# A change to a kernel

A Trainium2 kernel in raw Bass. Each change is traced through the code before it is run; then its result is given, and at the end why.

## The inputs

From the reference program:

~~~python
kernel_name = 'mk_adj_resnorm_d1_adj_256_44df92'
_drawn_inputs = setup_inputs
def setup_inputs(seed: int = 0):
    np.random.seed(seed)
    _w = jnp.asarray
    def _rec_inputs():
        import jax
        import jax.numpy as jnp
        _gk = jax.random.key(seed)
        x = -0.0005146 + 1 * jax.random.normal(jax.random.fold_in(_gk, 1), (8, 2048, 256), jnp.float32)
        _w = (1.0 + jnp.arange(2048, dtype=jnp.float32)) ** -0.5
        _w = _w / _w.mean()
        _pij = jnp.clip(0.015625 * _w[:, None] * _w[None, :], 0.0, 1.0)
        _a = jax.random.uniform(jax.random.fold_in(_gk, 2), (8, 2048, 2048)) < _pij
        adj = _a.astype(jnp.int32)
        return x, adj
    x, adj = _rec_inputs()
    def _L0_gnn_setup():
        import jax, jax.numpy as jnp
        import numpy as np
        B, N, C, OUT, S = (4, 2048, 256, 256, 25)
        DENSITY = 0.008
        key = jax.random.key(seed)
        kA, kX, kW = jax.random.split(key, 3)
        A = jax.random.bernoulli(kA, DENSITY, (B, N, N)).astype(jnp.int32)
        X = jax.random.normal(kX, (B, N, C), dtype=jnp.float32)
        W = jax.random.normal(kW, (2 * C, OUT), dtype=jnp.float32) * np.float32(1.0 / np.sqrt(2 * C))
        b = jnp.zeros((OUT,), dtype=jnp.float32)
        return {'A': A, 'X': X, 'W': W, 'b': b}
    _L0_gnn_all = _L0_gnn_setup()
    _L0_gnn_in = {k: v for k, v in _L0_gnn_all.items() if k in ('W', 'b', )}
    del _L0_gnn_all
    return {
        "x": x,
        "adj": adj,
        "L0_gnn_W": _L0_gnn_in["W"],
        "L0_gnn_b": _L0_gnn_in["b"],
    }
def setup_inputs(seed=0):
    import zlib
    import numpy as np
    out = dict(_drawn_inputs(seed))
    spreads = {'L0_gnn_b': (0.0, 0.1)}
    factors = {}
    for name, (base, spread) in spreads.items():
        noise = np.random.default_rng([zlib.crc32(name.encode()), seed]).standard_normal(out[name].shape)
        drawn = base * np.exp(spread * noise) if base else spread * noise
        out[name] = jnp.asarray(drawn.astype(out[name].dtype))
    for name, factor in factors.items():
        out[name] = (out[name] * factor).astype(out[name].dtype)
    return out
~~~

## The kernel

This version passes the check below.

~~~python
from contextlib import ExitStack
import concourse.bass as bass
from concourse import mybir
P = 128
S = 25
WINDOW = (2, 3, 4, 4, 5, 5, 6, 6)
LOW = len(WINDOW)
LOW_A = 5
FAR = S - LOW
WORD = 8
TOP = 32
WORDS_KEPT = S + 1
CAND = WORDS_KEPT * WORD
SELF = 1024.0
PARTS = 3
BANK = 512
EPS = 1e-5
SHARE = 8
BIG = 3.4028234663852886e38
ALU = mybir.AluOpType
ACT = mybir.ActivationFunctionType
AX = mybir.AxisListType
BF16 = mybir.dt.bfloat16
F16 = mybir.dt.float16
F32 = mybir.dt.float32
I32 = mybir.dt.int32
def build(nc, x, adj, w, bias, out):
    B, N, C = x.shape
    OUT = w.shape[1]
    TILES = B * N // P
    PAIRS = TILES // 2
    PER_GRAPH = N // P
    PPG = PER_GRAPH // 2
    CHUNKS = N // P
    NW = N // WORD
    WPC = P // WORD
    CT = C // P
    KT = w.shape[0] // P
    WIN = max(WINDOW)
    HOTS = sum(WINDOW)
    HOT_AT = [sum(WINDOW[:q]) for q in range(LOW)]
    OFF = N + WORD
    assert TILES % 2 == 0 and PER_GRAPH % 2 == 0 and KT == 2 * CT
    assert LOW == 8 and 2 * LOW <= S
    assert CT == 2 and LOW_A <= LOW - 2 and LOW % 2 == 0
    assert 1 < WIN and WIN * P < SELF and 2 * WIN * P <= N and N <= 2 * SELF
    x_rows = x.rearrange("b n c -> (b n) c")
    x_tiles = x.rearrange("b (t p) c -> (b t) p c", p=P)
    x_heads = x[:, 0:WIN * P, :].rearrange("b (c p) f -> b p c f", p=P)
    adj_tiles = adj.rearrange("b (t p) m -> (b t) p m", p=P)
    out_tiles = out.rearrange("b (t p) c -> (b t) p c", p=P)
    with ExitStack() as ctx:
        def sb(name, shape, dt):
            return ctx.enter_context(nc.sbuf_tensor(name, shape, dt))
        def ps(name, shape, dt):
            return ctx.enter_context(nc.psum_tensor(name, shape, dt))
        def sem(name):
            return ctx.enter_context(nc.semaphore(name))
        ident_b = sb("ident_b", [P, P], BF16)
        ident_f = sb("ident_f", [P, P], F32)
        ones_b = sb("ones_b", [P, P], BF16)
        before_b = sb("before_b", [P, P], BF16)
        pack_f = sb("pack_f", [P, WPC], F32)
        pack_tmp = sb("pack_tmp", [P, WPC, WORD], F32)
        pack = sb("pack", [P, WPC], BF16)
        word_rank = sb("word_rank", [1, 2, NW], BF16)
        one_b = sb("one_b", [1, P], BF16)
        bit_of = sb("bit_of", [P, WORDS_KEPT, WORD], I32)
        behind = sb("behind", [P, WORDS_KEPT, WORD], F32)
        row_base = sb("row_base", [P, PAIRS], F32)
        edge = sb("edge", [P, LOW], F32)
        ones_row = sb("ones_row", [1, P], F32)
        ones_col = sb("ones_col", [P, 1], F32)
        w_sb = sb("w_sb", [P, KT, OUT], F32)
        b_row = sb("b_row", [1, OUT], F32)
        eps_col = sb("eps_col", [P, 1], F32)
        adj_sb = sb("adj_sb", [P, 2, N], I32)
        x_sb = sb("x_sb", [P, 2, C], F32)
        sign = sb("sign", [P, 2, N], BF16)
        mask_t = sb("mask_t", [P, 2, N], BF16)
        rank = sb("rank", [P, 2, WIN * P], F16)
        hot = sb("hot", [P, 2, HOTS * P], BF16)
        got = sb("got", [P, 2, FAR + 1, C], F32)
        index = sb("index", [P, 2, FAR], I32)
        index_low = sb("index_low", [P, 2, LOW], I32)
        flag = sb("flag", [1, 2], I32)
        low = sb("low", [P, 2], F32)
        high = sb("high", [P, 2], F32)
        agg = sb("agg", [P, 2, C], F32)
        h_t = sb("h_t", [P, 2, KT * P], F32)
        y = sb("y", [P, 2, OUT], F32)
        total = sb("total", [P, 2], F32)
        minus_mean = sb("minus_mean", [P, 2], F32)
        squares = sb("squares", [P, OUT], F32)
        spread = sb("spread", [P, 2], F32)
        std = sb("std", [P, 2], F32)
        rstd = sb("rstd", [P, 2], F32)
        shift = sb("shift", [P, 2], F32)
        result = sb("result", [P, 2, OUT], F32)
        got_low = sb("got_low", [P, LOW, C], F32)
        x_rest = sb("x_rest", [P, WIN, C], F32)
        parts_next = sb("parts_next", [P, WIN, PARTS, C], BF16)
        parts = sb("parts", [P, WIN, PARTS, C], BF16)
        numbered = sb("numbered", [P, NW], F32)
        key = sb("key", [P, NW], F32)
        word_top = sb("word_top", [P, TOP], F32)
        word_int = sb("word_int", [P, WORDS_KEPT], I32)
        word_at = sb("word_at", [P, WORDS_KEPT], I32)
        bits_on = sb("bits_on", [P, WORDS_KEPT, WORD], I32)
        score = sb("score", [P, WORDS_KEPT, WORD], F32)
        cand = sb("cand", [P, CAND], F32)
        top = sb("top", [P, TOP], F32)
        first = sb("first", [P, 1], F32)
        spare = sb("spare", [P, FAR], F32)
        empty_low = sb("empty_low", [P, LOW], F32)
        fill = sb("fill", [P, FAR], F32)
        chosen = sb("chosen", [P, FAR], F32)
        outside = sb("outside", [P, LOW], F32)
        over = sb("over", [P, LOW], F32)
        all_max = sb("all_max", [P, C], F32)
        turned_ps = ps("turned_ps", [P, N], BF16)
        rank_ps = turned_ps[:].bitcast(F32)
        flag_ps = rank_ps[0:1, WIN * P:WIN * P + LOW]
        bits_ps = ps("bits_ps", [P, 2, NW], F32)
        low_ps = ps("low_ps", [P, LOW, C], F32)
        at_ps = low_ps[:, LOW - 1, :]
        xt_ps = low_ps[:, LOW - 2, :]
        layer_ps = ps("layer_ps", [P, BANK], F32)
        const_pool = sem("const_pool")
        const_vec = sem("const_vec")
        weights_in = sem("weights_in")
        adj_in = [sem(f"adj_in{i}") for i in range(2)]
        x_in = [sem(f"x_in{i}") for i in range(2)]
        sign_ready = sem("sign_ready")
        turned = sem("turned")
        mask_ready = sem("mask_ready")
        ranks_in_ps = sem("ranks_in_ps")
        rank_ready = sem("rank_ready")
        bits_ready = sem("bits_ready")
        numbered_ready = sem("numbered_ready")
        bits_used = sem("bits_used")
        hot_ready = sem("hot_ready")
        index_ready = sem("index_ready")
        over_ready = sem("over_ready")
        flag_in_ps = sem("flag_in_ps")
        flag_ready = sem("flag_ready")
        far_begun = sem("far_begun")
        low_begun = sem("low_begun")
        flag_known = sem("flag_known")
        flag_seen = sem("flag_seen")
        gathered = [sem(f"gathered{i}") for i in range(2)]
        low_gathered = sem("low_gathered")
        low_settled = sem("low_settled")
        got_used = sem("got_used")
        low_ready = sem("low_ready")
        low_used = sem("low_used")
        agg_ready = sem("agg_ready")
        xt_ready = sem("xt_ready")
        xt_moved = sem("xt_moved")
        at_ready = sem("at_ready")
        at_moved = sem("at_moved")
        layer_ready = sem("layer_ready")
        y_ready = sem("y_ready")
        mean_ready = sem("mean_ready")
        spread_ready = sem("spread_ready")
        std_ready = sem("std_ready")
        rstd_ready = sem("rstd_ready")
        shift_ready = sem("shift_ready")
        result_ready = sem("result_ready")
        stored = [sem(f"stored{i}") for i in range(2)]
        split_in = sem("split_in")
        part_ready = sem("part_ready")
        rest_ready = sem("rest_ready")
        parts_placed = sem("parts_placed")
        vec = sem("vec")
        CONST_FILLS = 13 + WORD + LOW
        CONST_POOL = CONST_FILLS + 4 + WORD
        block = ctx.enter_context(nc.Block())
        @block.sync
        def _(sp):
            def load_adj(t, i):
                sp.dma_start(adj_sb[:, i, :], adj_tiles[t]).then_inc(adj_in[i], 16)
            def load_x(t, i):
                sp.dma_start(x_sb[:, i, :], x_tiles[t]).then_inc(x_in[i], 16)
            def load_split(g):
                sp.dma_start(x_rest[:], x_heads[g]).then_inc(split_in, 16)
            def store(t, i):
                sp.dma_start(out_tiles[t], result[:, i, :]).then_inc(stored[i], 16)
            def step(j, i, adj=True, features=True):
                if adj:
                    sp.wait_ge(sign_ready, 2 * j + i + 2)
                    load_adj(2 * j + (i + 3), 1 - i)
                if features:
                    sp.wait_ge(y_ready, 2 * j + i)
                    load_x(2 * j + (i + 1), 1 - i)
                sp.wait_ge(result_ready, 2 * j + i)
                store(2 * j + (i - 1), 1 - i)
            load_adj(0, 0)
            load_adj(1, 1)
            load_split(0)
            load_x(0, 0)
            load_x(1, 1)
            sp.dma_start(w_sb[:], w.rearrange("(k p) o -> p k o", p=P)).then_inc(weights_in, 16)
            sp.dma_start(b_row[:], bias.rearrange("(a o) -> a o", a=1)).then_inc(weights_in, 16)
            for i in range(2):
                sp.wait_ge(sign_ready, i + 1)
                load_adj(2 + i, i)
            sp.wait_ge(sign_ready, 3)
            load_adj(4, 0)
            sp.wait_ge(y_ready, 1)
            load_x(2, 0)
            sp.wait_ge(result_ready, 1)
            store(0, 0)
            with sp.Fori(1, PAIRS - 2) as j:
                with sp.If(j % PPG == PPG - 2):
                    sp.wait_ge(part_ready, PARTS * ((j + 2) // PPG))
                    load_split((j + 2) // PPG)
                step(j, 0)
                step(j, 1)
            step(PAIRS - 2, 0)
            step(PAIRS - 2, 1, adj=False)
            step(PAIRS - 1, 0, adj=False)
            step(PAIRS - 1, 1, adj=False, features=False)
            sp.wait_ge(result_ready, TILES)
            store(TILES - 1, 1)
            for i in range(2):
                sp.wait_ge(stored[i], 16 * PAIRS)
        @block.gpsimd
        def _(pool):
            pool.memset(ident_b[:], 0.0).then_inc(const_pool, 1)
            pool.memset(ident_f[:], 0.0).then_inc(const_pool, 1)
            pool.memset(pack_tmp[:], 0.0).then_inc(const_pool, 1)
            pool.memset(ones_row[:], 1.0).then_inc(const_pool, 1)
            pool.memset(ones_col[:], 1.0).then_inc(const_pool, 1)
            pool.memset(ones_b[:], 1.0).then_inc(const_pool, 1)
            pool.memset(before_b[:], 1.0).then_inc(const_pool, 1)
            pool.memset(eps_col[:], EPS).then_inc(const_pool, 1)
            pool.memset(one_b[:], 1.0).then_inc(const_pool, 1)
            pool.memset(word_rank[:, 0, :], 0.0).then_inc(const_pool, 1)
            pool.iota(word_rank[:, 1, :], pattern=[[-256, NW]], base=256 * NW, channel_multiplier=0,
                      allow_small_or_imprecise_dtypes=True).then_inc(const_pool, 1)
            pool.iota(behind[:], pattern=[[0, WORDS_KEPT], [-1, WORD]], base=WORD, channel_multiplier=0,
                      allow_small_or_imprecise_dtypes=True).then_inc(const_pool, 1)
            pool.iota(row_base[:].rearrange("p (b h) -> p b h", b=B), pattern=[[N, B], [0, PPG]],
                      base=OFF, channel_multiplier=0,
                      allow_small_or_imprecise_dtypes=True).then_inc(const_pool, 1)
            for c in range(WORD):
                pool.memset(bit_of[:, :, c], 1 << (WORD - 1 - c)).then_inc(const_pool, 1)
            for q in range(LOW):
                pool.memset(edge[:, q:q + 1], float(OFF - WINDOW[q] * P)).then_inc(const_pool, 1)
            pool.wait_ge(const_pool, CONST_FILLS)
            for m in (ident_b, ident_f):
                pool.affine_select(out=m[:], in_=m[:], compare_op=ALU.not_equal, fill=1.0, base=0,
                                   pattern=[[-1, P]], channel_multiplier=1).then_inc(const_pool, 1)
            pool.affine_select(out=before_b[:], in_=before_b[:], compare_op=ALU.is_gt, fill=0.0, base=0,
                               pattern=[[1, P]], channel_multiplier=-1).then_inc(const_pool, 1)
            for c in range(WORD):
                pool.affine_select(out=pack_tmp[:, :, c], in_=pack_tmp[:, :, c], compare_op=ALU.not_equal,
                                   fill=float(1 << (WORD - 1 - c)), base=-c, pattern=[[-WORD, WPC]],
                                   channel_multiplier=1).then_inc(const_pool, 1)
            pool.wait_ge(const_pool, CONST_POOL - 1)
            pool.affine_select(out=before_b[:], in_=before_b[:], compare_op=ALU.not_equal, fill=SELF, base=0,
                               pattern=[[-1, P]], channel_multiplier=1).then_inc(const_pool, 1)
            def gather(out, at, done):
                pool.indirect_dma_start(
                    out=out, out_offset=None, in_=x_rows,
                    in_offset=bass.IndirectOffsetOnAxis(ap=at, axis=0)).then_inc(done, 16)
            def step(j, i, used_before=True, reduced_before=True):
                pool.wait_ge(index_ready, 2 * j + i + 1)
                if used_before:
                    pool.wait_ge(got_used, 2 * j + i - 1)
                pool.sem_inc(far_begun, 1)
                for s in range(FAR):
                    gather(got[:, i, s, :], index[:, i, s:s + 1], gathered[i])
                pool.wait_ge(flag_ready, 2 * j + i + 1)
                pool.sem_inc(flag_known, 1)
                overflow = pool.value_load(flag[0:1, i:i + 1])
                with pool.If(overflow != 0):
                    if reduced_before:
                        pool.wait_ge(agg_ready, 2 * j + i)
                    pool.sem_inc(low_begun, 1)
                    for q in range(LOW):
                        gather(got_low[:, q, :], index_low[:, i, q:q + 1], low_gathered)
                    pool.drain()
                pool.sem_inc(low_settled, 1)
            step(0, 0, used_before=False, reduced_before=False)
            step(0, 1, used_before=False)
            with pool.Fori(1, PAIRS) as j:
                step(j, 0)
                step(j, 1)
        @block.scalar
        def _(act):
            def make_mask(j, i):
                act.wait_ge(adj_in[i], 16 * (j + 1))
                act.activation(sign[:, i, :], adj_sb[:, i, :], ACT.Sign).then_inc(sign_ready, 1)
            def move_mask(j, i):
                act.wait_ge(turned, 2 * j + i + 1)
                act.activation(mask_t[:, i, :], turned_ps[:], ACT.Square).then_inc(mask_ready, 1)
            def move_rank(j, i):
                act.wait_ge(ranks_in_ps, 2 * j + i + 1)
                act.activation(rank[:, i, :], rank_ps[:, 0:WIN * P], ACT.Copy).then_inc(rank_ready, 1)
            def move_numbered(j, i):
                act.wait_ge(bits_ready, 2 * j + i + 1)
                act.activation(numbered[:], bits_ps[:, 1, :], ACT.Copy).then_inc(numbered_ready, 1)
            def move_x(j, i):
                act.wait_ge(xt_ready, 2 * j + i + 1)
                act.activation(h_t[:, i, 0:C], xt_ps, ACT.Copy).then_inc(xt_moved, 1)
            def move_agg(j, i):
                act.wait_ge(at_ready, 2 * j + i + 1)
                act.activation(h_t[:, i, C:2 * C], at_ps, ACT.Copy).then_inc(at_moved, 1)
            def finish(j, i, stored_before=True):
                at = slice(i, i + 1)
                act.wait_ge(y_ready, 2 * j + i + 1)
                act.activation(minus_mean[:, at], total[:, at], ACT.Copy, scale=-1.0 / OUT).then_inc(mean_ready, 1)
                act.wait_ge(mean_ready, 2 * j + i + 1)
                act.activation(squares[:], y[:, i, :], ACT.Square, bias=minus_mean[:, at],
                               accum_out=spread[:, at]).then_inc(spread_ready, 1)
                act.wait_ge(spread_ready, 2 * j + i + 1)
                act.activation(std[:, at], spread[:, at], ACT.Sqrt, bias=eps_col[:],
                               scale=1.0 / OUT).then_inc(std_ready, 1)
                act.wait_ge(rstd_ready, 2 * j + i + 1)
                act.activation(shift[:, at], minus_mean[:, at], ACT.Copy, scale=rstd[:, at]).then_inc(shift_ready, 1)
                if stored_before:
                    act.wait_ge(stored[i], 16 * j)
                act.wait_ge(shift_ready, 2 * j + i + 1)
                act.activation(result[:, i, :], y[:, i, :], ACT.Identity, bias=shift[:, at],
                               scale=rstd[:, at]).then_inc(result_ready, 1)
            def make_part(g, n, placed_before=True):
                if n == 0:
                    act.wait_ge(split_in, 16 * (g + 1))
                    if placed_before:
                        act.wait_ge(parts_placed, g)
                else:
                    act.wait_ge(rest_ready, (PARTS - 1) * g + n)
                act.activation(parts_next[:, :, n, :], x_rest[:], ACT.Copy).then_inc(part_ready, 1)
            act.wait_ge(const_pool, CONST_FILLS)
            for i in range(2):
                make_mask(0, i)
                move_mask(0, i)
                move_rank(0, i)
                move_numbered(0, i)
            make_mask(1, 0)
            for n in range(PARTS):
                make_part(0, n, placed_before=False)
            def step(j, i, first=False, last=False, stored_before=True, near=None):
                move_x(j, i)
                if not last:
                    move_mask(j + 1, i)
                if not first:
                    finish(j - 1 + i, 1 - i, stored_before)
                if not last:
                    move_rank(j + 1, i)
                if near is not None:
                    with act.If(near):
                        make_part((j + 2) // PPG, 1 + i)
                if not (last or i == 1 and isinstance(j, int) and j == PAIRS - 2):
                    make_mask(j + 1 + i, 1 - i)
                if not last:
                    move_numbered(j + 1, i)
                move_agg(j, i)
            step(0, 0, first=True)
            step(0, 1, stored_before=False)
            step(1, 0, stored_before=False)
            step(1, 1)
            with act.Fori(2, PAIRS - 2) as j:
                with act.If(j % PPG == PPG - 2):
                    make_part((j + 2) // PPG, 0)
                step(j, 0, near=(j % PPG == PPG - 2))
                step(j, 1, near=(j % PPG == PPG - 2))
            step(PAIRS - 2, 0)
            step(PAIRS - 2, 1)
            step(PAIRS - 1, 0, last=True)
            step(PAIRS - 1, 1, last=True)
            finish(PAIRS - 1, 1)
        @block.tensor
        def _(pe):
            def turn_mask(j, i, chunks=range(CHUNKS), flag_before=True):
                if chunks[0] == 0:
                    pe.wait_ge(sign_ready, 2 * j + i + 1)
                    if flag_before:
                        pe.wait_ge(flag_ready, 2 * j + i - 1)
                for c in chunks:
                    mm = pe.transpose(turned_ps[:, c * P:(c + 1) * P], sign[:, i, c * P:(c + 1) * P], ident_b[:])
                if chunks[-1] == CHUNKS - 1:
                    mm.then_inc(turned, 1)
            def count(j, i, first=False):
                pe.wait_ge(mask_ready, 2 * j + i + 1)
                for a in range(0, WIN, BANK // P):
                    b = min(a + BANK // P, WIN)
                    pe.matmul(rank_ps[:, a * P:b * P], before_b[:], mask_t[:, i, a * P:b * P],
                              start=True, stop=False, skip_group_check=True)
                    for c in range(b - 1):
                        to = max(a, c + 1)
                        mm = pe.matmul(rank_ps[:, to * P:b * P].rearrange("p (c r) -> p c r", r=P), ones_b[:],
                                       mask_t[:, i, None, c * P:(c + 1) * P].to_broadcast([P, b - to, P]),
                                       start=False, stop=(c == b - 2), skip_group_check=True)
                mm.then_inc(ranks_in_ps, 1)
                if not first:
                    pe.wait_ge(bits_used, 2 * j + i)
                pe.matmul(bits_ps[:], one_b[:], word_rank[:], start=True, stop=False, skip_group_check=True)
                for c in range(CHUNKS):
                    mm = pe.matmul(bits_ps[:, :, c * WPC:(c + 1) * WPC], mask_t[:, i, c * P:(c + 1) * P],
                                   pack[:, None, :].to_broadcast([P, 2, WPC]), start=False, stop=(c == CHUNKS - 1),
                                   skip_group_check=True)
                mm.then_inc(bits_ready, 1)
            def turn_x(j, i):
                pe.wait_ge(x_in[i], 16 * (j + 1))
                for c in range(CT):
                    mm = pe.transpose(xt_ps[:, c * P:(c + 1) * P], x_sb[:, i, c * P:(c + 1) * P], ident_f[:])
                mm.then_inc(xt_ready, 1)
            def fetch(i, q):
                for c in range(WINDOW[q]):
                    at = (HOT_AT[q] + c) * P
                    for n in range(PARTS):
                        mm = pe.matmul(low_ps[:, q, :], hot[:, i, at:at + P], parts[:, c, n, :],
                                       start=(c == 0 and n == 0), stop=(c == WINDOW[q] - 1 and n == PARTS - 1),
                                       skip_group_check=True)
                return mm
            def fetch_a(j, i, g, first=False):
                pe.wait_ge(hot_ready, 2 * j + i + 1)
                pe.wait_ge(parts_placed, g + 1)
                if not first:
                    pe.wait_ge(low_used, 2 * j + i)
                for q in range(LOW_A):
                    fetch(i, q)
            def fetch_b(j, i):
                for q in range(LOW_A, LOW):
                    if q == LOW - 2:
                        pe.wait_ge(xt_moved, 2 * j + i + 1)
                    mm = fetch(i, q)
                mm.then_inc(low_ready, 1)
            def sum_over(j, i, ranks=None):
                pe.wait_ge(over_ready, 2 * j + i + 1)
                if ranks is not None:
                    pe.wait_ge(rank_ready, ranks)
                pe.matmul(flag_ps, ones_col[:], over[:], start=True, stop=True,
                          skip_group_check=True).then_inc(flag_in_ps, 1)
            def layer_x(j, i, first=False):
                if not first:
                    pe.wait_ge(y_ready, 2 * j + i)
                pe.wait_ge(xt_moved, 2 * j + i + 1)
                pe.matmul(layer_ps[:, 0:OUT], ones_row[:], b_row[:], start=True, stop=False)
                for k in range(CT):
                    pe.matmul(layer_ps[:, 0:OUT], h_t[:, i, k * P:(k + 1) * P], w_sb[:, k, :],
                              start=False, stop=False)
            def layer_agg(j, i, mask=None):
                pe.wait_ge(agg_ready, 2 * j + i + 1)
                for c in range(CT):
                    mm = pe.transpose(at_ps[:, c * P:(c + 1) * P], agg[:, i, c * P:(c + 1) * P], ident_f[:])
                mm.then_inc(at_ready, 1)
                if mask:
                    mask(range(SHARE))
                pe.wait_ge(at_moved, 2 * j + i + 1)
                for k in range(CT, KT):
                    mm = pe.matmul(layer_ps[:, 0:OUT], h_t[:, i, k * P:(k + 1) * P], w_sb[:, k, :],
                                   start=False, stop=(k == KT - 1))
                mm.then_inc(layer_ready, 1)
            def step(j, i, g, first=False, last=False):
                fetch_b(j, i)
                if not last:
                    count(j + 1, i)
                layer_x(j, i, first)
                if not (last and i == 1):
                    sum_over(j + i, 1 - i, ranks=None if last else 2 * j + i + 3)
                    fetch_a(j + i, 1 - i, g)
                if last or isinstance(j, int) and j == PAIRS - 2 and i == 1:
                    layer_agg(j, i)
                else:
                    layer_agg(j, i, lambda chunks: turn_mask(j + 1 + i, 1 - i, chunks))
                    turn_mask(j + 1 + i, 1 - i, range(SHARE, CHUNKS))
                if not (last and i == 1):
                    turn_x(j + i, 1 - i)
            pe.wait_ge(const_pool, CONST_POOL)
            pe.wait_ge(const_vec, 2)
            turn_mask(0, 0, flag_before=False)
            count(0, 0, first=True)
            pe.wait_ge(rank_ready, 1)
            turn_mask(0, 1, flag_before=False)
            count(0, 1)
            sum_over(0, 0, ranks=2)
            fetch_a(0, 0, 0, first=True)
            pe.wait_ge(weights_in, 32)
            turn_mask(1, 0)
            turn_x(0, 0)
            step(0, 0, 0, first=True)
            step(0, 1, 0)
            with pe.Fori(1, PAIRS - 2) as j:
                step(j, 0, j // PPG)
                step(j, 1, (j + 1) // PPG)
            step(PAIRS - 2, 0, B - 1)
            step(PAIRS - 2, 1, B - 1)
            step(PAIRS - 1, 0, B - 1, last=True)
            step(PAIRS - 1, 1, B - 1, last=True)
        @block.vector
        def _(dve):
            marks = [0]
            def mark(ins):
                ins.then_inc(vec, 1)
                marks[0] += 1
                return marks[0]
            def after(mark):
                dve.wait_ge(vec, mark)
            def restart():
                after(marks[0])
                dve.sem_clear(vec)
                marks[0] = 0
            def find(j, i, flag_before=True, done=None):
                def one_hot(q):
                    return dve.tensor_scalar(hot[:, i, HOT_AT[q] * P:(HOT_AT[q] + WINDOW[q]) * P],
                                             rank[:, i, 0:WINDOW[q] * P], SELF + q, None, ALU.is_equal)
                dve.wait_ge(numbered_ready, 2 * j + i + 1)
                m = mark(dve.scalar_tensor_tensor(key[:], bits_ps[:, 0, :], 512.0 * NW, numbered[:], ALU.mult,
                                                  ALU.min))
                dve.engine_nop().then_inc(bits_used, 1)
                if flag_before:
                    dve.wait_ge(flag_in_ps, 2 * j + i)
                    dve.tensor_reduce(flag[:, 1 - i:2 - i], flag_ps, AX.X, ALU.max).then_inc(flag_ready, 1)
                after(m)
                m = mark(dve.max(word_top[:, 0:8], key[:]))
                dve.wait_ge(rank_ready, 2 * j + i + 1)
                one_hot(0)
                after(m)
                m = mark(dve.match_replace(key[:], word_top[:, 0:8], key[:], 0.0))
                one_hot(1)
                after(m)
                m = mark(dve.max(word_top[:, 8:16], key[:]))
                one_hot(2)
                after(m)
                m = mark(dve.match_replace(key[:], word_top[:, 8:16], key[:], 0.0))
                one_hot(3)
                after(m)
                m = mark(dve.max(word_top[:, 16:24], key[:]))
                one_hot(4)
                after(m)
                m = mark(dve.match_replace(key[:], word_top[:, 16:24], key[:], 0.0))
                one_hot(5)
                after(m)
                m = mark(dve.max(word_top[:, 24:32], key[:]))
                one_hot(6)
                after(m)
                m = mark(dve.tensor_copy(word_int[:], word_top[:, 0:WORDS_KEPT]))
                one_hot(7).then_inc(hot_ready, 1)
                if done:
                    residual(*done)
                after(m)
                m = mark(dve.tensor_scalar(word_at[:], word_int[:], 8, 3, ALU.logical_shift_right,
                                           ALU.logical_shift_left))
                dve.tensor_tensor(bits_on[:], word_int[:, :, None].to_broadcast([P, WORDS_KEPT, WORD]),
                                  bit_of[:], ALU.bitwise_and)
                after(m)
                m = mark(dve.tensor_tensor(score[:], word_at[:, :, None].to_broadcast([P, WORDS_KEPT, WORD]),
                                           behind[:], ALU.add))
                after(m)
                m = mark(dve.scalar_tensor_tensor(cand[:], bits_on[:].rearrange("p a b -> p (a b)"), 0.0,
                                                  score[:].rearrange("p a b -> p (a b)"), ALU.is_gt, ALU.mult))
                for r in range(0, TOP, 8):
                    within = cand[:, 0:min((r + 8) * WORD, CAND)]
                    after(m)
                    m = mark(dve.max(top[:, r:r + 8], within))
                    if r + 8 < TOP:
                        after(m)
                        m = mark(dve.match_replace(within, top[:, r:r + 8], within, 0.0))
                n = mark(dve.tensor_scalar_max(first[:], top[:, 0:1], float(WORD + 1)))
                if done:
                    invert(*done)
                m = mark(dve.tensor_tensor(outside[:], top[:, 0:LOW], edge[:], ALU.is_le))
                after(n)
                n = mark(dve.tensor_scalar(empty_low[:], top[:, 0:LOW], 0.0, first[:], ALU.is_equal, ALU.mult))
                dve.tensor_copy(spare[:, 0:FAR - LOW], first[:].to_broadcast([P, FAR - LOW]))
                after(n)
                n = mark(dve.tensor_tensor(spare[:, FAR - LOW:FAR], empty_low[:], top[:, 0:LOW], ALU.add))
                after(m)
                dve.tensor_tensor(over[:], outside[:], top[:, S - LOW:S], ALU.mult).then_inc(over_ready, 1)
                after(n)
                n = mark(dve.scalar_tensor_tensor(fill[:], top[:, LOW:S], 0.0, spare[:], ALU.is_equal, ALU.mult))
                base = row_base[:, bass.ds(j, 1)]
                dve.tensor_scalar(index_low[:, i, :], spare[:, FAR - LOW:FAR], -1.0, base, ALU.mult, ALU.add)
                after(n)
                n = mark(dve.tensor_tensor(chosen[:], fill[:], top[:, LOW:S], ALU.add))
                dve.tensor_scalar(low[:, i:i + 1], top[:, S:S + 1], 0.0, -BIG, ALU.is_gt, ALU.mult)
                after(n)
                dve.tensor_scalar(index[:, i, :], chosen[:], -1.0, base, ALU.mult, ALU.add).then_inc(index_ready, 1)
                dve.tensor_scalar(high[:, i:i + 1], top[:, 0:1], 0.0, BIG, ALU.is_gt, ALU.mult)
            def reduce(j, i, near=None):
                dve.wait_ge(flag_ready, 2 * j + i + 1)
                dve.sem_inc(flag_seen, 1)
                overflow = dve.value_load(flag[0:1, i:i + 1])
                with dve.If(overflow != 0):
                    dve.wait_ge(low_settled, 2 * j + i + 1)
                    dve.wait_ge(low_ready, 2 * j + i + 1)
                    dve.tensor_reduce(got[:, i, FAR, :], got_low[:].rearrange("p q c -> p c q"), AX.X,
                                      ALU.max).then_inc(low_used, 1)
                with dve.If(overflow == 0):
                    dve.wait_ge(low_ready, 2 * j + i + 1)
                    dve.tensor_reduce(got[:, i, FAR, :], low_ps[:, 0:LOW, :].rearrange("p q c -> p c q"), AX.X,
                                      ALU.max).then_inc(low_used, 1)
                if near is not None:
                    with dve.If(near):
                        place_parts((j + 1) // PPG)
                dve.wait_ge(low_used, 2 * j + i + 1)
                dve.wait_ge(gathered[i], 16 * FAR * (j + 1))
                dve.tensor_reduce(all_max[:], got[:, i, :, :].rearrange("p k c -> p c k"), AX.X,
                                  ALU.max).then_inc(got_used, 1)
                dve.wait_ge(got_used, 2 * j + i + 1)
                dve.tensor_scalar(agg[:, i, :], all_max[:], low[:, i:i + 1], high[:, i:i + 1],
                                  ALU.max, ALU.min).then_inc(agg_ready, 1)
            def residual(j, i):
                dve.wait_ge(layer_ready, 2 * j + i + 1)
                dve.scalar_tensor_tensor(y[:, i, :], layer_ps[:, 0:OUT], 0.0, x_sb[:, i, :], ALU.max, ALU.add,
                                         accum_out=total[:, i:i + 1]).then_inc(y_ready, 1)
            def invert(j, i):
                dve.wait_ge(std_ready, 2 * j + i + 1)
                dve.reciprocal(rstd[:, i:i + 1], std[:, i:i + 1]).then_inc(rstd_ready, 1)
            def take_off(g, n):
                dve.wait_ge(part_ready, PARTS * g + n + 1)
                dve.tensor_tensor(x_rest[:], x_rest[:], parts_next[:, :, n, :], ALU.subtract).then_inc(rest_ready, 1)
            def place_parts(g):
                dve.wait_ge(part_ready, PARTS * (g + 1))
                dve.tensor_copy(parts[:], parts_next[:]).then_inc(parts_placed, 1)
            dve.wait_ge(const_pool, CONST_POOL)
            dve.tensor_reduce(pack_f[:], pack_tmp[:], AX.X, ALU.add).then_inc(const_vec, 1)
            dve.wait_ge(const_vec, 1)
            dve.tensor_copy(pack[:], pack_f[:]).then_inc(const_vec, 1)
            find(0, 0, flag_before=False)
            take_off(0, 0)
            take_off(0, 1)
            place_parts(0)
            find(0, 1)
            reduce(0, 0)
            find(1, 0, done=(0, 0))
            reduce(0, 1)
            restart()
            with dve.Fori(1, PAIRS - 1) as j:
                near = (j % PPG == PPG - 2)
                find(j, 1, done=(j - 1, 1))
                with dve.If(near):
                    with dve.If(j < PAIRS - 2):
                        take_off((j + 2) // PPG, 0)
                reduce(j, 0)
                find(j + 1, 0, done=(j, 0))
                with dve.If(near):
                    with dve.If(j < PAIRS - 2):
                        take_off((j + 2) // PPG, 1)
                reduce(j, 1, near=(j % PPG == PPG - 1))
                restart()
            find(PAIRS - 1, 1, done=(PAIRS - 2, 1))
            reduce(PAIRS - 1, 0)
            dve.wait_ge(flag_in_ps, TILES)
            dve.tensor_reduce(flag[:, 1:2], flag_ps, AX.X, ALU.max).then_inc(flag_ready, 1)
            for i in range(2):
                if i == 1:
                    reduce(PAIRS - 1, 1)
                residual(PAIRS - 1, i)
                invert(PAIRS - 1, i)
_INS = ["x", "adj", "L0_gnn_W", "L0_gnn_b"]
def kernel(**inputs):
    import numpy as np
    import concourse.bacc as bacc
    from concourse.bass_utils import run_bass_kernel_spmd
    nc = bacc.Bacc("TRN2", target_bir_lowering=False, num_devices=1)
    arrays, args = {}, []
    for name in _INS:
        a = np.ascontiguousarray(inputs[name])
        arrays[f"in_{name}"] = a
        args.append(nc.dram_tensor(f"in_{name}", a.shape, mybir.dt.from_np(a.dtype), kind="ExternalInput").ap())
    out = nc.dram_tensor("out", inputs["x"].shape, F32, kind="ExternalOutput").ap()
    build(nc, *args, out)
    return run_bass_kernel_spmd(nc, [arrays], core_ids=[0]).results[0]["out"]
~~~

## The check

Each version is built for the chip and then run in the instruction-level simulator with its race detector on. The run must end, and the outputs must be finite and agree with the reference within bounds. A version can fail by a data race, a semaphore race, a deadlock, NaN or inf, wrong values, a read of memory that it has not written, or a refusal by the build. The simulator fills memory that was never written with NaN and refuses most reads of bytes that still belong to an earlier tile. The race detector takes semaphore waits and drains, with what follows from them, as order. Queue order serves between TensorE's matmuls and transposes, except in the row-tile case below; on another engine it does not order a compute instruction's write after an earlier compute instruction's read, whatever the distance. It also counts as data races, when nothing orders them, two engines on one PSUM bank and 32-partition quadrant, reads included; two matmuls from different row tiles of one tiling mode into one bank and quadrant; and two Pool instructions in which different Q7 cores both read or both write the same 16 partitions, the cores being counted from each operand's start partition. A wait on an engine's compute instruction covers its earlier compute instructions. Most reads of SBUF or PSUM bytes last written under another tensor's name are refused, padding included.

## Change 1, to the kernel above

~~~diff
--- before.py
+++ after.py
@@ -80,7 +80,7 @@
         mask_t = sb("mask_t", [P, 2, N], BF16)
         rank = sb("rank", [P, 2, WIN * P], F16)
         hot = sb("hot", [P, 2, HOTS * P], BF16)
-        got = sb("got", [P, 2, FAR + 1, C], F32)
+        got = sb("got", [P, 2, FAR + 2, C], F32)
         index = sb("index", [P, 2, FAR], I32)
         index_low = sb("index_low", [P, 2, LOW], I32)
         flag = sb("flag", [1, 2], I32)
@@ -152,8 +152,10 @@
         low_gathered = sem("low_gathered")
         low_settled = sem("low_settled")
         got_used = sem("got_used")
-        low_ready = sem("low_ready")
-        low_used = sem("low_used")
+        low_a_ready = sem("low_a_ready")
+        low_a_used = sem("low_a_used")
+        low_b_ready = sem("low_b_ready")
+        low_b_used = sem("low_b_used")
         agg_ready = sem("agg_ready")
         xt_ready = sem("xt_ready")
         xt_moved = sem("xt_moved")
@@ -420,15 +422,16 @@
                 pe.wait_ge(hot_ready, 2 * j + i + 1)
                 pe.wait_ge(parts_placed, g + 1)
                 if not first:
-                    pe.wait_ge(low_used, 2 * j + i)
+                    pe.wait_ge(low_a_used, 2 * j + i)
                 for q in range(LOW_A):
-                    fetch(i, q)
+                    mm = fetch(i, q)
+                mm.then_inc(low_a_ready, 1)
             def fetch_b(j, i):
                 for q in range(LOW_A, LOW):
                     if q == LOW - 2:
                         pe.wait_ge(xt_moved, 2 * j + i + 1)
                     mm = fetch(i, q)
-                mm.then_inc(low_ready, 1)
+                mm.then_inc(low_b_ready, 1)
             def sum_over(j, i, ranks=None):
                 pe.wait_ge(over_ready, 2 * j + i + 1)
                 if ranks is not None:
@@ -581,23 +584,30 @@
                 after(n)
                 dve.tensor_scalar(index[:, i, :], chosen[:], -1.0, base, ALU.mult, ALU.add).then_inc(index_ready, 1)
                 dve.tensor_scalar(high[:, i:i + 1], top[:, 0:1], 0.0, BIG, ALU.is_gt, ALU.mult)
+            def reduce_a(j, i):
+                dve.wait_ge(low_a_ready, 2 * j + i + 1)
+                dve.tensor_reduce(got[:, i, FAR, :], low_ps[:, 0:LOW_A, :].rearrange("p q c -> p c q"), AX.X,
+                                  ALU.max).then_inc(low_a_used, 1)
             def reduce(j, i, near=None):
                 dve.wait_ge(flag_ready, 2 * j + i + 1)
                 dve.sem_inc(flag_seen, 1)
                 overflow = dve.value_load(flag[0:1, i:i + 1])
                 with dve.If(overflow != 0):
                     dve.wait_ge(low_settled, 2 * j + i + 1)
-                    dve.wait_ge(low_ready, 2 * j + i + 1)
+                    dve.wait_ge(low_b_ready, 2 * j + i + 1)
+                    dve.wait_ge(low_a_used, 2 * j + i + 1)
                     dve.tensor_reduce(got[:, i, FAR, :], got_low[:].rearrange("p q c -> p c q"), AX.X,
-                                      ALU.max).then_inc(low_used, 1)
+                                      ALU.max)
+                    dve.tensor_reduce(got[:, i, FAR + 1, :], got_low[:].rearrange("p q c -> p c q"), AX.X,
+                                      ALU.max).then_inc(low_b_used, 1)
                 with dve.If(overflow == 0):
-                    dve.wait_ge(low_ready, 2 * j + i + 1)
-                    dve.tensor_reduce(got[:, i, FAR, :], low_ps[:, 0:LOW, :].rearrange("p q c -> p c q"), AX.X,
-                                      ALU.max).then_inc(low_used, 1)
+                    dve.wait_ge(low_b_ready, 2 * j + i + 1)
+                    dve.tensor_reduce(got[:, i, FAR + 1, :], low_ps[:, LOW_A:LOW, :].rearrange("p q c -> p c q"),
+                                      AX.X, ALU.max).then_inc(low_b_used, 1)
                 if near is not None:
                     with dve.If(near):
                         place_parts((j + 1) // PPG)
-                dve.wait_ge(low_used, 2 * j + i + 1)
+                dve.wait_ge(low_b_used, 2 * j + i + 1)
                 dve.wait_ge(gathered[i], 16 * FAR * (j + 1))
                 dve.tensor_reduce(all_max[:], got[:, i, :, :].rearrange("p k c -> p c k"), AX.X,
                                   ALU.max).then_inc(got_used, 1)
@@ -626,9 +636,12 @@
             take_off(0, 1)
             place_parts(0)
             find(0, 1)
+            reduce_a(0, 0)
             reduce(0, 0)
+            reduce_a(0, 1)
             find(1, 0, done=(0, 0))
             reduce(0, 1)
+            reduce_a(1, 0)
             restart()
             with dve.Fori(1, PAIRS - 1) as j:
                 near = (j % PPG == PPG - 2)
@@ -637,16 +650,19 @@
                     with dve.If(j < PAIRS - 2):
                         take_off((j + 2) // PPG, 0)
                 reduce(j, 0)
+                reduce_a(j, 1)
                 find(j + 1, 0, done=(j, 0))
                 with dve.If(near):
                     with dve.If(j < PAIRS - 2):
                         take_off((j + 2) // PPG, 1)
                 reduce(j, 1, near=(j % PPG == PPG - 1))
+                reduce_a(j + 1, 0)
                 restart()
             find(PAIRS - 1, 1, done=(PAIRS - 2, 1))
             reduce(PAIRS - 1, 0)
             dve.wait_ge(flag_in_ps, TILES)
             dve.tensor_reduce(flag[:, 1:2], flag_ps, AX.X, ALU.max).then_inc(flag_ready, 1)
+            reduce_a(PAIRS - 1, 1)
             for i in range(2):
                 if i == 1:
                     reduce(PAIRS - 1, 1)
~~~

### Trace

1. The hunks, in diff order.
- `got` grows from `FAR + 1` = 18 to `FAR + 2` = 19 planes per slot.
- `low_ready` / `low_used` become `low_a_ready`, `low_a_used`, `low_b_ready`, `low_b_used`.
- `fetch_a` waits on `low_a_used` and increments `low_a_ready`. `fetch_b` increments `low_b_ready`.
- A new `reduce_a` reads `low_ps[:, 0:LOW_A, :]` into `got[:, i, FAR, :]`.
- `reduce` waits on the b semaphores. Without overflow it reads `low_ps[:, LOW_A:LOW, :]` into plane `FAR + 1`. With overflow it rewrites both planes from `got_low`.
- Calls of `reduce_a` are placed in the prologue, the loop and the tail.

2. Space for `got`. Growth is 2 × 256 × 4 = 2048 bytes per partition. The large tensors are `adj_sb` 16384, `sign` and `mask_t` 8192 each, `hot` 17920, `got` 38912, `got_low` 8192, `x_rest` 6144 and the two parts tensors 9216 each. With the rest the sum is about 156,000 bytes, far below the roughly 208 KiB usable. No fault here.

3. Are planes `FAR` and `FAR + 1` written before `all_max` reads 19 planes? Gathers fill 0..16. `reduce_a(j, i)` fills 17 and is called before every `reduce(j, i)`: (0,0), (0,1), (1,0), then (j,1) and (j+1,0) in the loop, and (PAIRS-1,1) at the tail. Either branch of `reduce` fills 18. `all_max` waits `low_b_used >= 2*j+i+1`, whose increment is on a DVE instruction behind `reduce_a`; a wait on an engine's compute instruction covers its earlier compute instructions. This closes, including the unincremented first overflow write. That write also follows a wait on `low_a_used`, so it is ordered after `reduce_a`'s write to plane 17.

4. Can `reduce_a` overwrite plane 17 before the previous use of the slot was read? `reduce_a(1, 0)` follows `reduce(0, 0)`, which itself waited `got_used >= 1` before making `agg`. The same holds for every later use of a slot.

5. Does an early `reduce_a` block DVE for ever? `reduce_a(0, 0)` needs `low_a_ready >= 1` from `fetch_a(0, 0)`, which needs `over_ready >= 1`, `hot_ready >= 1`, `parts_placed >= 1` and rank 2. DVE has issued `find(0, 0)`, `place_parts(0)` and `find(0, 1)` by then. `reduce_a(0, 1)` needs `fetch_a(0, 1)` in PE `step(0, 0)`: before it, `count(1, 0)` needs `bits_used >= 2` (given by `find(0, 1)`), and `sum_over(0, 1)` needs `rank_ready >= 3`, which ACT reaches in its `step(0, 0)` with no `finish`. `fetch_a` needs `low_a_used >= 1`, already given.

6. Loop trip j, `reduce_a(j, 1)` ahead of `find(j + 1, 0)`. PE's `count(j+1, 0)` needs `bits_used >= 2j+2`, given by `find(j, 1)`. ACT's `finish(j-1, 1)`, ahead of `move_rank(j+1, 0)`, needs `residual` and `invert` of (j-1, 1), both done inside `find(j, 1)`. For `reduce_a(j+1, 0)`, `fetch_a(j+1, 0)` needs `parts_placed >= (j+1)//PPG + 1`; at a graph's end `place_parts` is in the preceding `reduce(j, 1, near=...)`. At the tail, `last=True` drops the rank wait, and `find(PAIRS-1, 1)` supplies `over_ready` and `hot_ready`. No cycle is found.

7. Are the new waits exact? Each a or b semaphore gets one increment per tile: `low_a_used` from `reduce_a`, `low_b_used` from exactly one of the two branches. Each has one producing engine, and none is cleared. No semaphore race shows.

8. How does the split fall on PSUM banks? `low_ps` is `[P, 8, 256]` F32: 1024 bytes per q, 8192 bytes over four 2 KiB banks. The pairs are q0–1, q2–3, q4–5 and q6–7. `LOW_A = 5` puts q4 in the a part and q5 in the b part, in the same bank (third of the tensor), on all 128 partitions. Each quadrant of it is therefore shared. The Trainium skill's PSUM page states that a TensorE write and a VectorE access in one bank and quadrant collide even at different columns, without hardware arbitration.

9. Can `fetch_b(j, i)` write q5 while `reduce_a(j, i)` reads q4? First trip: after `fetch_a(0, 0)`, PE waits `weights_in >= 32`; `turn_mask(1, 0)` waits `sign_ready >= 3` and `flag_ready >= 1`; `turn_x(0, 0)` waits `x_in`. Then `fetch_b(0, 0)` starts with `fetch(0, 5)`. Its only own wait, `xt_moved`, stands at q == 6, after q5.

`flag_ready >= 1` is incremented inside `find(0, 1)`, before `reduce_a(0, 0)` in DVE program order. It does not cover the later reduction. Nothing PE waits on there depends on `low_a_used >= 1`. In the other direction, `reduce_a` waits only `low_a_ready >= 1`, raised at q4's end, before q5 is issued. The pair is unordered in the third bank.

10. Does a middle trip add the order? For (j, 1), `fetch_a(j, 1)` is followed by `layer_agg(j, 0)`, which waits `agg_ready >= 2j+1`. DVE raises that in `reduce(j, 0)`, ahead of `reduce_a(j, 1)`. The mask turn waits `flag_ready >= 2j+1`, also earlier. `turn_x(j, 1)` waits for input only. `fetch_b(j, 1)` then writes q5 with no wait covering `reduce_a(j, 1)`. The overlap is open on every tile.

11. Is the opposite pair ordered, the b reduction against the next `fetch_a`? `reduce(0, 0)` reads q5–q7 after `low_b_ready >= 1`. PE's `fetch_a(0, 1)` waits `low_a_used >= 1`, satisfied by `reduce_a(0, 0)`, before that reduction. It then writes q4 in the bank from which q5 is being read. `low_b_used` is never waited on by PE. In the original, `low_used` covered the whole tensor. This is a second unordered bank pair.

12. Do the overlays `xt_ps` (q6) and `at_ps` (q7) lose their order? `layer_agg(j, i)` waits `agg_ready >= 2j+i+1`, after the b reduction, and precedes `turn_x`. `fetch_b` waits `xt_moved` before q6, and `at_moved` was waited on before q7 is rewritten. These close. The first matmul into q5 clears the bank's `has_written` bits, but q4's group has already finished and its data stays, so accumulation itself is not damaged.

13. Operands: `reduce_a` and the b reduction are VectorE reads of PSUM with SBUF output, legal for that engine. The overflow pair reads SBUF only.

14. Weighing: space, counts and progress close. The first fault met is q5's `fetch_b` matmul against `reduce_a`'s read of q4 in one bank and quadrant, already at tile (0, 0). It is unordered on the semaphore graph on every schedule. The b reduction against the next `fetch_a` repeats it. The forecast is a data race of the PSUM-bank kind.

Verdict before the run: it fails with a data race (chance of passing: 3 in 100).

### Result

The version failed with a data race.

~~~text
PsumBankConflict: PSUM bank conflict (core 0): DVE READ(low_ps) and the earlier PE WRITE(low_ps) both use PSUM bank 5, partitions 0-31, and nothing orders them: the earlier instruction is PE instruction #172 and engine DVE is only synchronized with PE instructions through #141.
Prior Instruction I-1109 :  PE Matmult out=[dt.float32@low_ps_set+1280:[[2048, 128], [1, 256]]] in=[dt.bfloat16@parts_set+3072:[[4608, 128], [1, 256]], dt.bfloat16@hot_set+2816:[[8960, 128], [1, 128]]] start_tensor_calc=False stop_tensor_calc=False tile_size=(128, 128) tile_position=(0, 0) 
Current Instruction I-2498 : DVE TensorReduce wait:S[low_a_ready]>=1 out=[dt.float32@got_set+4352:[[9728, 128], [1, 256]]] in=[dt.float32@low_ps_set:[[2048, 128], [1, 256], [256, 5]]] op=AluOpType.max axis=AxisListType.X  update:S[low_a_used]++1
~~~

## Trying a fix

Steps 8 to 10 found this fault. The message's PE write at `low_ps_set+1280` is q5 (5 × 256), in PSUM bank 5 with q4; the DVE read is `reduce_a` on q0–4, synchronized with PE only through #141, before #172. Moving `LOW_A` to a bank edge also cures step 11's pair.

~~~diff
--- before.py
+++ after.py
@@ -6,5 +6,5 @@
 WINDOW = (2, 3, 4, 4, 5, 5, 6, 6)
 LOW = len(WINDOW)
-LOW_A = 5
+LOW_A = 4
 FAR = S - LOW
 WORD = 8
@@ -43,5 +43,5 @@
     assert TILES % 2 == 0 and PER_GRAPH % 2 == 0 and KT == 2 * CT
     assert LOW == 8 and 2 * LOW <= S
-    assert CT == 2 and LOW_A <= LOW - 2 and LOW % 2 == 0
+    assert CT == 2 and LOW_A <= LOW - 2 and LOW % 2 == 0 and LOW_A * C % BANK == 0
     assert 1 < WIN and WIN * P < SELF and 2 * WIN * P <= N and N <= 2 * SELF
     x_rows = x.rearrange("b n c -> (b n) c")
~~~

With `LOW_A = 4`, the a part has banks 3 and 4, guarded by `low_a_used`. The b part has banks 5 and 6; its rewriting follows `agg_ready`, and q4 and q5 share no bank with `xt_ps`. No wait or space total changes, and 4 × 256 satisfies the new assertion. Every q is still fetched and reduced once. The remaining risk is an order that the old whole-tensor `low_used` supplied and this first race hid; the recounted waits show none. Chance of passing: 93 in 100.

The patched version passed the check.

The pass bears out the bank split: no reported pair remains, and progress holds. The patched version was not run on a chip. The patch cures the fault by placement, adding no wait. It gives up one plane of the early part: q4 is now fetched and reduced in the b part. The tightened assertion was not tested alone. The text before the patch counts step 10 among the finders, but that step's claim about middle tiles is wrong.

## Why change 1 failed

The deciding rule, in the check and on the Trainium skill's PSUM page, is that two engines may not access one bank and quadrant with nothing ordering them, even at disjoint columns.

Before the change, one reduction followed all eight q, and `low_used` held back the next `fetch_a`, so whether the `LOW_A` split fell on a bank edge did not matter.

On a chip an overlap raises `PSUM_COLLISION` and gives wrong reads, so a chip is exposed too (not run).

The trace in hindsight. Steps 8 and 9 decided it, naming the reported pair at tile (0, 0).

Step 10 is false. "The mask turn waits `flag_ready >= 2j+1`": `turn_mask(j + 1, 1)` waits 2(j+1)+1−1 = 2j+2. That increment is in `find(j + 1, 0)`, after `reduce_a(j, 1)`, so it orders that tile. "The overlap is open on every tile": `turn_mask(j + 2, 0)` likewise covers (j+1, 0). The q5 pair stays open only at (0, 0), (PAIRS−1, 0) and (PAIRS−1, 1).

Step 11's second pair is real by the code, though the message does not report it. The patched version lacks it, as q4 and q5 both belong to the b part. Its pass supports steps 5 and 6 on progress.

To carry over. When one PSUM reduction is split into two with separate semaphores, check that the split falls on a 2 KiB bank boundary or that waits order the two engines in both directions on the shared bank, and compute each remaining wait's exact value in the prologue, a middle trip and the tail before calling a pair ordered or open.
